# Expert stages: deeper unroll of the token-tile pipeline, with the matching expert-table padding and input-semaphore wait

A Trainium2 kernel in raw Bass, reviewed for correctness before it was run.

## The reference

~~~python
import numpy as np
import jax
import jax.numpy as jnp
def _softmax(x, axis=-1):
    return jax.nn.softmax(x, axis=axis)
def _gelu(x):
    return jax.nn.gelu(x, approximate=True)
def _silu(x):
    return jax.nn.silu(x)
def _sigmoid(x):
    return jax.nn.sigmoid(x)
def _layernorm(x, axis=-1, eps=1e-05):
    m = jnp.mean(x, axis=axis, keepdims=True)
    v = jnp.var(x, axis=axis, keepdims=True)
    return (x - m) / jnp.sqrt(v + eps)
def _scatter_add(tgt, idx, src, axis=0):
    return tgt.at[idx].add(src)
def _segment_sum(src, seg, n):
    return jax.ops.segment_sum(src, seg, n)
kernel_name = 'mk_prb_d2_jaxref_r8_dec247'
def setup_inputs(seed: int=0):
    np.random.seed(seed)
    _w = jnp.asarray
    def _L0_attn_setup():
        import jax, jax.numpy as jnp
        import numpy as np
        E2M1_GRID = jnp.array([0.0, 0.5, 1.0, 1.5, 2.0, 3.0, 4.0, 6.0], dtype=jnp.float32)
        E2M1_MIDS = (E2M1_GRID[1:] + E2M1_GRID[:-1]) / 2.0
        FP4_MAX = 6.0
        FP8_E4M3_MAX = 448.0
        def nvfp4_quant_dequant(w):
            O, I = w.shape
            w16 = w.reshape(O, I // 128, 8, 16)
            amax128 = jnp.max(jnp.abs(w16), axis=(-2, -1))
            outer = amax128 / (FP4_MAX * FP8_E4M3_MAX)
            outer = jnp.where(outer > 0, outer, 1.0)
            amax16 = jnp.max(jnp.abs(w16), axis=-1)
            inner = amax16 / FP4_MAX / outer[..., None]
            inner = inner.astype(jnp.float8_e4m3fn).astype(jnp.float32)
            scale = outer[..., None] * inner
            safe = jnp.where(scale > 0, scale, 1.0)[..., None]
            code = w16 / safe
            a = jnp.abs(code)
            idx = jnp.searchsorted(E2M1_MIDS, a)
            q = E2M1_GRID[idx] * jnp.sign(code)
            return (q * scale[..., None]).reshape(O, I)
        key = jax.random.key(seed)
        k0, k1, k2 = jax.random.split(key, 3)
        B, S, H = (2, 256, 256)
        hidden_states = jax.random.normal(k0, (B, S, H), dtype=jnp.float32)
        w_qkv = jax.random.normal(k1, (3 * H, H), dtype=jnp.float32) * 0.023
        w_o = jax.random.normal(k2, (H, H), dtype=jnp.float32) * 0.023
        w_qkv = nvfp4_quant_dequant(w_qkv)
        w_o = nvfp4_quant_dequant(w_o)
        return {'hidden_states': hidden_states, 'w_qkv': w_qkv, 'w_o': w_o}
    _L0_attn_in = _L0_attn_setup()
    def _L0_ffn_setup():
        import jax, jax.numpy as jnp
        import numpy as np
        TOP_K = 2
        key = jax.random.key(seed)
        k0, k1, k2, k3 = jax.random.split(key, 4)
        B, S, D, E, H = (4, 128, 256, 16, 128)
        x = jax.random.normal(k0, (B, S, D), jnp.float32) * 0.02
        Wg = jax.random.normal(k1, (E, D), jnp.float32) * 0.02
        balance_bias = jnp.zeros((E,), jnp.float32)
        W1 = jax.random.normal(k2, (E, D, H), jnp.float32) * 0.02
        W2 = jax.random.normal(k3, (E, H, D), jnp.float32) * 0.02
        return {'x': x, 'Wg': Wg, 'balance_bias': balance_bias, 'W1': W1, 'W2': W2}
    _L0_ffn_in = _L0_ffn_setup()
    def _L1_attn_setup():
        import jax, jax.numpy as jnp
        import numpy as np
        D_MODEL = 256
        key = jax.random.key(seed)
        kx, kw, kb = jax.random.split(key, 3)
        B, T, D = (4, 512, D_MODEL)
        x = jax.random.normal(kx, (B, T, D), dtype=jnp.float32)
        scale = 1.0 / np.sqrt(D)
        W = jax.random.uniform(kw, (D, 3 * D), dtype=jnp.float32, minval=-scale, maxval=scale)
        b = jax.random.uniform(kb, (3 * D,), dtype=jnp.float32, minval=-scale, maxval=scale)
        return {'x': x, 'W': W, 'b': b}
    _L1_attn_in = _L1_attn_setup()
    def _L1_ffn_setup():
        import jax, jax.numpy as jnp
        import numpy as np
        TOP_K = 4
        key = jax.random.key(seed)
        ks = jax.random.split(key, 8)
        B, S, D, E, H, HS = (2, 256, 256, 16, 128, 512)
        scaled = lambda k, shape, fan: jax.random.normal(k, shape, jnp.float32) * fan ** (-0.5)
        return {'x': jax.random.normal(ks[0], (B, S, D), jnp.float32), 'w_router': scaled(ks[1], (D, E), D), 'we1': scaled(ks[2], (E, D, H), D), 'we3': scaled(ks[3], (E, D, H), D), 'we2': scaled(ks[4], (E, H, D), H), 'ws1': scaled(ks[5], (D, HS), D), 'ws3': scaled(ks[6], (D, HS), D), 'ws2': scaled(ks[7], (HS, D), HS)}
    _L1_ffn_in = _L1_ffn_setup()
    _d = {'L0_attn_hidden_states': _L0_attn_in['hidden_states'], 'L0_attn_w_qkv': _L0_attn_in['w_qkv'], 'L0_attn_w_o': _L0_attn_in['w_o'], 'L0_ffn_Wg': _L0_ffn_in['Wg'], 'L0_ffn_balance_bias': _L0_ffn_in['balance_bias'], 'L0_ffn_W1': _L0_ffn_in['W1'], 'L0_ffn_W2': _L0_ffn_in['W2'], 'L1_attn_W': _L1_attn_in['W'], 'L1_attn_b': _L1_attn_in['b'], 'L1_ffn_w_router': _L1_ffn_in['w_router'], 'L1_ffn_we1': _L1_ffn_in['we1'], 'L1_ffn_we3': _L1_ffn_in['we3'], 'L1_ffn_we2': _L1_ffn_in['we2'], 'L1_ffn_ws1': _L1_ffn_in['ws1'], 'L1_ffn_ws3': _L1_ffn_in['ws3'], 'L1_ffn_ws2': _L1_ffn_in['ws2']}
    _x0 = _d['L0_attn_hidden_states']
    _d['L0_attn_hidden_states'] = jax.random.normal(jax.random.fold_in(jax.random.key(seed), 1), (1, 2048, 256), dtype=_x0.dtype)
    del _x0
    return _d
def reference(L0_attn_hidden_states, L0_attn_w_qkv, L0_attn_w_o, L0_ffn_Wg, L0_ffn_balance_bias, L0_ffn_W1, L0_ffn_W2, L1_attn_W, L1_attn_b, L1_ffn_w_router, L1_ffn_we1, L1_ffn_we3, L1_ffn_we2, L1_ffn_ws1, L1_ffn_ws3, L1_ffn_ws2):
    def _L0_attn_ref(hidden_states, w_qkv, w_o):
        import jax, jax.numpy as jnp
        import numpy as np
        E2M1_GRID = jnp.array([0.0, 0.5, 1.0, 1.5, 2.0, 3.0, 4.0, 6.0], dtype=jnp.float32)
        E2M1_MIDS = (E2M1_GRID[1:] + E2M1_GRID[:-1]) / 2.0
        FP4_MAX = 6.0
        FP8_E4M3_MAX = 448.0
        def nvfp4_quant_dequant(w):
            O, I = w.shape
            w16 = w.reshape(O, I // 128, 8, 16)
            amax128 = jnp.max(jnp.abs(w16), axis=(-2, -1))
            outer = amax128 / (FP4_MAX * FP8_E4M3_MAX)
            outer = jnp.where(outer > 0, outer, 1.0)
            amax16 = jnp.max(jnp.abs(w16), axis=-1)
            inner = amax16 / FP4_MAX / outer[..., None]
            inner = inner.astype(jnp.float8_e4m3fn).astype(jnp.float32)
            scale = outer[..., None] * inner
            safe = jnp.where(scale > 0, scale, 1.0)[..., None]
            code = w16 / safe
            a = jnp.abs(code)
            idx = jnp.searchsorted(E2M1_MIDS, a)
            q = E2M1_GRID[idx] * jnp.sign(code)
            return (q * scale[..., None]).reshape(O, I)
        B, S, H = hidden_states.shape
        num_heads = 16
        head_dim = H // num_heads
        qkv = jnp.einsum('bsh,oh->bso', hidden_states, w_qkv)
        qkv = qkv.reshape(B, S, 3, num_heads, head_dim)
        qkv = jnp.transpose(qkv, (2, 0, 3, 1, 4))
        q, k, v = (qkv[0], qkv[1], qkv[2])
        scale = 1.0 / jnp.sqrt(jnp.float32(head_dim))
        scores = jnp.einsum('bhqd,bhkd->bhqk', q, k) * scale
        causal = jnp.tril(jnp.ones((S, S), dtype=bool))
        scores = jnp.where(causal, scores, jnp.finfo(scores.dtype).min)
        probs = jax.nn.softmax(scores, axis=-1)
        attn = jnp.einsum('bhqk,bhkd->bhqd', probs, v)
        attn = jnp.transpose(attn, (0, 2, 1, 3)).reshape(B, S, H)
        return jnp.einsum('bsh,oh->bso', attn, w_o)
    def _L0_ffn_ref(x, Wg, balance_bias, W1, W2):
        import jax, jax.numpy as jnp
        import numpy as np
        TOP_K = 2
        B, S, D = x.shape
        E = Wg.shape[0]
        xf = x.reshape(-1, D)
        T = xf.shape[0]
        gate_logits = xf @ Wg.T
        gate_scores = jax.nn.sigmoid(gate_logits + balance_bias)
        topk_scores, topk_idx = jax.lax.top_k(gate_scores, TOP_K)
        topk_scores = topk_scores / (topk_scores.sum(-1, keepdims=True) + 1e-06)
        combine = jnp.zeros((T, E), xf.dtype).at[jnp.arange(T)[:, None], topk_idx].add(topk_scores)
        h = jax.nn.silu(jnp.einsum('td,edh->teh', xf, W1))
        out = jnp.einsum('teh,te,ehd->td', h, combine, W2)
        return out.reshape(B, S, D)
    def _L1_attn_ref(x, W, b):
        import jax, jax.numpy as jnp
        import numpy as np
        D_MODEL = 256
        qkv = x @ W + b
        q, k, v = jnp.split(qkv, 3, axis=-1)
        qn = q / jnp.linalg.norm(q, axis=1, keepdims=True)
        kn = k / jnp.linalg.norm(k, axis=1, keepdims=True)
        kv = jnp.sum(kn * v, axis=1, keepdims=True)
        return qn * kv
    def _L1_ffn_ref(x, w_router, we1, we3, we2, ws1, ws3, ws2):
        import jax, jax.numpy as jnp
        import numpy as np
        TOP_K = 4
        B, S, D = x.shape
        T = B * S
        E = w_router.shape[1]
        xt = x.reshape(T, D)
        probs = jax.nn.softmax(xt @ w_router, axis=-1)
        top_w, top_i = jax.lax.top_k(probs, TOP_K)
        top_w = top_w / jnp.sum(top_w, axis=-1, keepdims=True)
        cw = jnp.zeros((T, E), xt.dtype).at[jnp.arange(T)[:, None], top_i].add(top_w)
        g = jax.nn.silu(jnp.einsum('td,edh->teh', xt, we1)) * jnp.einsum('td,edh->teh', xt, we3)
        g = g * cw[:, :, None]
        moe_out = jnp.einsum('teh,ehd->td', g, we2)
        shared = jax.nn.silu(xt @ ws1) * (xt @ ws3) @ ws2
        k = TOP_K
        out = shared / (k + 1) + moe_out * (k / (k + 1))
        return out.reshape(B, S, D)
    x = L0_attn_hidden_states
    xn = _layernorm(x, axis=-1)
    x = x + _L0_attn_ref(xn, L0_attn_w_qkv, L0_attn_w_o) + _L0_ffn_ref(xn, L0_ffn_Wg, L0_ffn_balance_bias, L0_ffn_W1, L0_ffn_W2)
    xn = _layernorm(x, axis=-1)
    x = x + _L1_attn_ref(xn, L1_attn_W, L1_attn_b) + _L1_ffn_ref(xn, L1_ffn_w_router, L1_ffn_we1, L1_ffn_we3, L1_ffn_we2, L1_ffn_ws1, L1_ffn_ws3, L1_ffn_ws2)
    return x
_drawn_inputs = setup_inputs
def setup_inputs(seed=0):
    import zlib
    import numpy as np
    out = dict(_drawn_inputs(seed))
    spreads = {'L0_ffn_balance_bias': (0.0, 1.703)}
    factors = {'L0_attn_w_qkv': 4.097,
     'L0_attn_w_o': 4.103,
     'L1_attn_b': 8.0,
     'L0_ffn_Wg': 4.732,
     'L0_ffn_W1': 3.829,
     'L0_ffn_W2': 3.702}
    for name, (base, spread) in spreads.items():
        noise = np.random.default_rng([zlib.crc32(name.encode()), seed]).standard_normal(out[name].shape)
        drawn = base * np.exp(spread * noise) if base else spread * noise
        out[name] = jnp.asarray(drawn.astype(out[name].dtype))
    for name, factor in factors.items():
        out[name] = (out[name] * factor).astype(out[name].dtype)
    return out
~~~

## The kernel before

This version passed the check below.

Parts that the change does not touch are left out, as marked.

~~~python
from contextlib import ExitStack
import concourse.bass as bass
from concourse import mybir
ALU = mybir.AluOpType
ACT = mybir.ActivationFunctionType
F32 = mybir.dt.float32
BF16 = mybir.dt.bfloat16
I32 = mybir.dt.int32
U32 = mybir.dt.uint32
AX_X = mybir.AxisListType.X
P = 128
S = 2048
D = 256
T = S // P
KH = D // P
CH = 512
C = S // CH
TC = CH // P
NH = 16
HD = D // NH
HG = 4
NG = NH // HG
E = 16
HID = 128
HS = 512
TOP0, TOP1 = 2, 4
NT0 = S * TOP0 // P + E - 1
NT1 = S * TOP1 // P + E - 1
EPAD = 8
EPS = 1e-5
NEG = -1e30
PARTS = 3
Q_PART = [0, 0, 0, 1, 1, 2]
K_PART = [0, 1, 2, 0, 1, 0]
TERMS = len(Q_PART)
KROWS = TERMS * HD
MDMA = PARTS
MROWS = KROWS + PARTS
# ... lines 39 to 49 left out
class Memory:
    def __init__(self, nc, ctx):
        self.nc, self.ctx = nc, ctx
    def sb(self, name, shape, dt=F32):
        return self.ctx.enter_context(self.nc.sbuf_tensor(name, shape, dt))
    def ps(self, name, shape, dt=F32):
        return self.ctx.enter_context(self.nc.psum_tensor(name, shape, dt))
    def sem(self, name):
        return self.ctx.enter_context(self.nc.semaphore(name))
    def scratch(self, name, shape, dt=F32):
        return self.nc.dram_tensor(name, shape, dt, kind="Internal").ap()
# ... lines 61 to 81 left out
def route(dve, step, r, scores, top, tiles, eps, factor, masks_ready, ranks_ready, slots_ready):
# ... lines 83 to 126 left out
    dve.tensor_copy(r["slot"][:, 0:top, :], r["slotf"][:, 0:top, :]).then_inc(slots_ready, 1)
    step.then(dve.tensor_tensor(r["ended"][:, 0:tiles, :], r["end"][0:1, :].unsqueeze(1).to_broadcast([1, tiles, E]),
                                r["iota_t"][0:1, 0:tiles].unsqueeze(2).to_broadcast([1, tiles, E]), ALU.is_le))
    step.then(dve.tensor_reduce(r["tilef"][:, 0:tiles], r["ended"][:, 0:tiles, :], AX_X, ALU.add))
    step.then(dve.tensor_scalar(r["tilef"][:, 0:tiles], r["tilef"][:, 0:tiles], float(E - 1), None, ALU.min))
    dve.tensor_copy(r["tile_e"][:, EPAD:EPAD + tiles], r["tilef"][:, 0:tiles]).then_inc(slots_ready, 1)
def route_ranks(pe, r, masks_ready, ranks_ready):
    pe.wait_ge(masks_ready, 1)
# ... lines 135 to 137 left out
def stage_project(nc, m, a):
    with ExitStack() as ctx:
# ... lines 140 to 155 left out
        r["ps_rank"], r["ps_count"] = ps_r[:, 0, :], ps_r[:, 1, :]
        x_in = [l.sem(f"a_x_in{c}") for c in range(C)]
        w_in = l.sem("a_w_in")
        g_in = l.sem("a_g_in")
# ... lines 160 to 175 left out
        def _(sp):
            for c in range(C):
                sp.dma_start(m.x[:, c * TC:(c + 1) * TC, :],
                             a["x"][0, c * CH:(c + 1) * CH, :].rearrange("(i p) d -> p i d", p=P)).then_inc(x_in[c], 16)
            sp.wait_ge(zero_ready, 1)
            for buf, tiles in ((m.xd0, NT0), (m.xd1, NT1)):
                flat = buf.rearrange("(p j) d -> p (j d)", p=P)
                for at in range(0, tiles * D, 2048):
# ... lines 184 to 193 left out
        def _(pool):
# ... lines 195 to 210 left out
            step(pool.memset(m.v_all[:, :, :, :], 0.0))
            step(pool.memset(m.r["tile_e"][:, :], 0))
            step.sync()
            step(pool.tensor_scalar(m.mask_f[:, :], m.before_f[:, :], NEG, None, ALU.mult))
# ... lines 215 to 217 left out
            for n in range(4 * C):
# ... lines 219 to 221 left out
                pool.tensor_tensor(parts[:, n % 2, 2, :], rest[:, n % 2, :], parts[:, n % 2, 1, :],
                                   ALU.subtract).then_inc(low_ready, 1)
            pool.wait_ge(cleared, 16 * sum(-(-t * D // 2048) for t in (NT0, NT1)))
            pool.wait_ge(slots_ready, 1)
            for k in range(TOP0):
# ... lines 227 to 244 left out
                    act.wait_ge(qk_done, n + 1)
                    if n >= 2:
                        act.wait_ge(parts_out[n % 2], 16 * (n // 2))
                    act.copy(parts[:, n % 2, 0, :], ps_qk[n % 2][:, :]).then_inc(high_ready, 1)
            act.wait_ge(logit_ready, 1)
            act.activation(scores[:, :, :], scores[:, :, :], ACT.Exp, scale=-1.0).then_inc(exp_ready, 1)
        @block.vector
        def _(dve):
            step = Steps(dve, step_sem)
            for c in range(C):
                dve.wait_ge(x_in[c], 16)
                norm_chunk(dve, step, m.x, xn, stat, c, std_wanted, std_ready)
                step.sync()
                dve.sem_inc(xn_ready, 1)
                if c == 0:
                    dve.wait_ge(consts, 1)
                    step(dve.tensor_copy(m.ident16[:, :], m.ident[:, :]))
                    step(dve.tensor_copy(m.ones16[:, :], m.ones_f[:, :]))
                    step(dve.tensor_copy(m.before16[:, :], m.before_f[:, :]))
                    step(dve.tensor_copy(m.mask16[:, :], m.mask_f[:, :]))
            for c in range(C):
                for n in range(4 * c, 4 * c + 4):
                    dve.wait_ge(high_ready, n + 1)
                    if n >= 2:
                        dve.wait_ge(low_ready, n - 1)
                    dve.tensor_tensor(rest[:, n % 2, :], ps_qk[n % 2][:, :], parts[:, n % 2, 0, :],
                                      ALU.subtract).then_inc(rest_ready, 1)
                for i in range(c * TC, (c + 1) * TC):
                    dve.wait_ge(v_done, i + 1)
                    dve.tensor_copy(m.v_all[:, i, :, 0:HD],
                                    ps_v[i % 2][:, :].rearrange("p (h d) -> p h d", d=HD)).then_inc(v_copied, 1)
            dve.wait_ge(b_in, 16)
            dve.wait_ge(l_done, T)
            dve.tensor_tensor(scores[:, :, :], ps_l[:, :, :], bias[:, :].unsqueeze(1).to_broadcast([P, T, E]),
                              ALU.add).then_inc(logit_ready, 1)
            dve.wait_ge(exp_ready, 1)
            step.then(dve.tensor_scalar(scores[:, :, :], scores[:, :, :], 1.0, None, ALU.add))
            step.then(dve.reciprocal(scores[:, :, :], scores[:, :, :]))
            route(dve, step, r, scores, TOP0, NT0, 1e-6, 1.0, masks_ready, ranks_ready, slots_ready)
        @block.tensor
        def _(pe):
            pe.wait_ge(consts, 1)
            for c in range(C):
                pe.wait_ge(xn_ready, c + 1)
                for i in range(c * TC, (c + 1) * TC):
                    if i >= 2:
                        pe.wait_ge(xt_ready, i - 1)
                    for k in range(KH):
                        mm = pe.transpose(ps_t[i % 2][:, k, :], xn[:, i, k * P:(k + 1) * P], m.ident[:, :])
                    mm.then_inc(t_done, 1)
                if c == 0:
                    pe.wait_ge(w_in, 16)
                    pe.wait_ge(g_in, 16)
                pe.wait_ge(xt_ready, (c + 1) * TC)
                for n in range(4 * c, 4 * c + 4):
                    if n >= 2:
                        pe.wait_ge(rest_ready, n - 1)
                    for k in range(KH):
                        mm = pe.matmul(ps_qk[n % 2][:, :], wqkv[:, k, (n % 4) * P:(n % 4 + 1) * P],
                                       xt[:, k, c * CH:(c + 1) * CH], start=(k == 0), stop=(k == KH - 1))
                    mm.then_inc(qk_done, 1)
                for i in range(c * TC, (c + 1) * TC):
                    if i >= 2:
                        pe.wait_ge(v_copied, i - 1)
                    for k in range(KH):
                        mm = pe.matmul(ps_v[i % 2][:, :], xt[:, k, i * P:(i + 1) * P], wqkv[:, k, 2 * D:3 * D],
                                       start=(k == 0), stop=(k == KH - 1))
                    mm.then_inc(v_done, 1)
                    for k in range(KH):
                        mm = pe.matmul(ps_l[:, i, :], xt[:, k, i * P:(i + 1) * P], wg[:, k, :],
                                       start=(k == 0), stop=(k == KH - 1))
                    mm.then_inc(l_done, 1)
            route_ranks(pe, r, masks_ready, ranks_ready)
def common(nc, m):
    m.x = m.sb("x_res", [P, T, D])
    m.ident = m.sb("ident", [P, P])
    m.ident16 = m.sb("ident16", [P, P], BF16)
    m.ones_f = m.sb("ones_f", [P, P])
    m.ones16 = m.sb("ones16", [P, P], BF16)
    m.before_f = m.sb("before_f", [P, P])
    m.before16 = m.sb("before16", [P, P], BF16)
    m.mask_f = m.sb("mask_f", [P, P])
    m.mask16 = m.sb("mask16", [P, P], BF16)
    m.iota_i = m.sb("iota_i", [P, P], I32)
    m.iota_f = m.sb("iota_f", [P, P])
    m.within = m.sb("within", [P, E * T])
    m.stat = {"bn": m.sb("bn", [P, T, 6]), "mv": m.sb("mv", [P, T, 2]), "var": m.sb("var", [P, T]),
              "std": m.sb("std", [P, T]), "tmp": m.sb("ln_tmp", [P, T])}
    m.r = {
        "best": m.sb("best", [P, T, 8]), "arg": m.sb("arg", [P, T, 8], U32), "argf": m.sb("argf", [P, T, 8]),
        "hot": m.sb("hot", [P, TOP1, T, E]), "any": m.sb("any", [P, T, E]), "any16": m.sb("any16", [P, T, E], BF16),
        "sum": m.sb("top_sum", [P, T]), "weight": m.sb("weight", [P, T, TOP1]),
        "count": m.sb("count", [P, E, T]), "before": m.sb("before", [P, E, T]), "total": m.sb("total", [P, E]),
        "total_i": m.sb("total_i", [P, E], I32), "end": m.sb("end", [P, E]),
        "slotf": m.sb("slotf", [P, TOP1, T]), "slot": m.sb("slot", [P, TOP1, T], U32),
        "ended": m.sb("ended", [1, NT1, E]), "tilef": m.sb("tilef", [1, NT1]), "tile_e": m.sb("tile_e", [1, EPAD + NT1 + EPAD], I32),
        "iota_e": m.iota_f[:, 0:E].unsqueeze(1), "iota_t": m.iota_f, "ones_e": m.ones_f[:, 0:E],
        "within": m.within, "before16": m.before16, "ones16": m.ones16,
    }
    m.xd0 = m.scratch("xd0", [NT0 * P, D])
    m.xd1 = m.scratch("xd1", [NT1 * P, D])
    m.yd0 = m.scratch("yd0", [NT0 * P, D])
    m.yd1 = m.scratch("yd1", [NT1 * P, D])
    m.qk_parts = m.scratch("qk_parts", [PARTS, 2 * D, S], BF16)
def attention_plan():
    def exps(g, c):
        return [("exp", g, c, k, pair) for k in range(TC * (c + 1)) for pair in range(HG // 2)]
    def maxes(g, c):
        out = []
        for i in range(TC):
            for j in range(c):
                out += [("max", g, c, [(h, i, j, CH)]) for h in range(HG)]
            w = (i + 1) * P
            per = CH // w
            per = 4 if per >= 4 else 2 if per >= 2 else 1
            out += [("max", g, c, [(h, i, c, w) for h in range(h0, h0 + per)]) for h0 in range(0, HG, per)]
        return out
    def lead(chunks):
        units = []
        for n, (g, c) in enumerate(chunks):
            mine = maxes(g, c)
            if n:
                mine.insert(min(4, len(mine)), ("turn", *chunks[n - 1]))
            units += mine
        return units + [("turn", *chunks[-1])]
    plan = lead([(0, 0), (0, 1)])
    for g in range(NG):
        for now, ahead in (([(g, 0), (g, 1)], [(g, 2)]), ([(g, 2)], [(g, 3)]),
                           ([(g, 3)], [(g + 1, 0), (g + 1, 1)] if g + 1 < NG else [])):
            e = [u for gc in now for u in exps(*gc)]
            s = lead(ahead) if ahead else []
            done = 0
            for n, u in enumerate(e):
                plan.append(u)
                upto = min(len(s) - 1, int((n + 1) / (0.85 * len(e)) * (len(s) - 1))) if s else 0
                if n >= 0.92 * len(e) or n == len(e) - 1:
                    upto = len(s)
                plan += s[done:upto]
                done = max(done, upto)
    return plan
def stage_attention(nc, m):
    plan = attention_plan()
    exps = [u for u in plan if u[0] == "exp"]
    rows = [u for u in plan if u[0] != "exp"]
    turns = [u for u in plan if u[0] == "turn"]
    with ExitStack() as ctx:
        l = Memory(nc, ctx)
        qs = [l.sb(f"qs{b}", [MROWS, C, HG, CH], BF16) for b in range(2)]
        ks = [l.sb(f"ks{b}", [MROWS, HG, S], BF16) for b in range(2)]
        NPB = 4
        probs = l.sb("probs", [P, NPB, 2, CH])
        part_max = [l.sb(f"part_max{b}", [P, HG, TC, C]) for b in range(2)]
        neg_max = l.sb("neg_max", [P, HG * TC])
        max_rest = l.sb("max_rest", [HG * TC, P])
        max_parts = [l.sb(f"max_parts{b}", [HG * TC, PARTS, P], BF16) for b in range(2)]
        ps_st = [l.ps(f"ps_st{b}", [P, 2, CH]) for b in range(2)]
        NSM = 3
        ps_max = [l.ps(f"ps_max{b}", [P, CH]) for b in range(NSM)]
        ps_o = l.ps("ps_o", [P, CH])
        stack_in = [l.sem(f"b_stack_in{b}") for b in range(2)]
        rows_in = [l.sem(f"b_rows_in{b}") for b in range(2)]
        ones_ready = l.sem("b_ones_ready")
        st_done, exp_done, pv_done = l.sem("b_st_done"), l.sem("b_exp_done"), l.sem("b_pv_done")
        o_copied = l.sem("b_o_copied")
        max_done, max_used = l.sem("b_max_done"), l.sem("b_max_used")
        neg_ready, parts_ready = l.sem("b_neg_ready"), l.sem("b_parts_ready")
        step_sem = l.sem("b_dve")
        block = ctx.enter_context(nc.Block())
        def last_exp(g, c):
            return max(n for n, u in enumerate(exps) if u[1:3] == (g, c)) + 1
        @block.sync
        def _(sp):
            for g in range(NG):
                if g >= 2:
                    sp.wait_ge(pv_done, last_exp(g - 2, C - 1))
                for t in range(TERMS):
                    rows_of = slice(t * HD, (t + 1) * HD)
                    src = m.qk_parts[K_PART[t], D + g * HG * HD:D + (g + 1) * HG * HD, :]
                    sp.dma_start(ks[g % 2][rows_of, :, :],
                                 src.rearrange("(h d) t -> d h t", d=HD)).then_inc(stack_in[g % 2], 16)
                    src = m.qk_parts[Q_PART[t], g * HG * HD:(g + 1) * HG * HD, :]
                    for c in range(C):
                        sp.dma_start(qs[g % 2][rows_of, c, :, :],
                                     src[:, c * CH:(c + 1) * CH].rearrange("(h d) t -> d h t", d=HD)
                                     ).then_inc(stack_in[g % 2], 16)
        @block.gpsimd
        def _(pool):
            for b in range(2):
                pool.memset(ks[b][KROWS:MROWS, :, :], 1.0).then_inc(ones_ready, 1)
            for n, (_, g, c) in enumerate(turns):
                pool.wait_ge(parts_ready, n + 1)
# ... lines 436 to 560 left out
                    mm.then_inc(max_done, 1)
                    state["row"] += 1
            while state["pv"] < len(exps):
                values()
def stage_output(nc, m, a):
    with ExitStack() as ctx:
        l = Memory(nc, ctx)
        wo = l.sb("wo", [P, KH, D])
        rec = l.sb("rec", [P, 2, NH])
        heads = l.sb("heads", [P, 2, NH, HD])
        heads_t = l.sb("heads_t", [P, 2, KH, P])
        ps_o = [l.ps(f"ps_oo{b}", [P, NG, P]) for b in range(2)]
        ps_h = [l.ps(f"ps_h{b}", [P, KH, P]) for b in range(2)]
        ps_w = [l.ps(f"ps_w{b}", [P, D]) for b in range(2)]
        w_in, turned, rec_ready = l.sem("c_w_in"), l.sem("c_turned"), l.sem("c_rec_ready")
        heads_ready, back, back_copied = l.sem("c_heads_ready"), l.sem("c_back"), l.sem("c_back_copied")
        w_done, added = l.sem("c_w_done"), l.sem("c_added")
        block = ctx.enter_context(nc.Block())
        @block.sync
        def _(sp):
            sp.dma_start(wo[:, :, :], a["w_o_t"].rearrange("(k p) o -> p k o", p=P)).then_inc(w_in, 16)
        @block.scalar
        def _(act):
            for i in range(T):
                act.wait_ge(back, i + 1)
                if i >= 2:
                    act.wait_ge(w_done, i - 1)
                act.copy(heads_t[:, i % 2, :, :], ps_h[i % 2][:, :, :]).then_inc(back_copied, 1)
        @block.vector
        def _(dve):
            def normalize(i):
                dve.wait_ge(turned, i + 1)
                if i >= 2:
                    dve.wait_ge(back, i - 1)
                    dve.wait_ge(heads_ready, i - 1)
                by_head = ps_o[i % 2][:, :, :].rearrange("p g (h w) -> p (g h) w", w=32)
                dve.reciprocal(rec[:, i % 2, :], by_head[:, :, HD]).then_inc(rec_ready, 1)
                dve.wait_ge(rec_ready, i + 1)
                dve.tensor_tensor(heads[:, i % 2, :, :], by_head[:, :, 0:HD],
                                  rec[:, i % 2, :].unsqueeze(2).to_broadcast([P, NH, HD]),
                                  ALU.mult).then_inc(heads_ready, 1)
            def add(i):
                dve.wait_ge(w_done, i + 1)
                dve.tensor_tensor(m.x[:, i, :], ps_w[i % 2][:, :], m.x[:, i, :], ALU.add).then_inc(added, 1)
            for i in range(T + 2):
                if i < T:
                    normalize(i)
                if i >= 2:
                    add(i - 2)
        @block.tensor
        def _(pe):
            pe.wait_ge(w_in, 16)
            for i in range(T + 2):
                if i < T:
                    if i >= 2:
                        pe.wait_ge(heads_ready, i - 1)
                    for g in range(NG):
                        mm = pe.transpose(ps_o[i % 2][:, g, :], m.o_t[:, g, i * P:(i + 1) * P], m.ident[:, :])
                    mm.then_inc(turned, 1)
                if 1 <= i <= T:
                    j = i - 1
                    pe.wait_ge(heads_ready, j + 1)
                    if j >= 2:
                        pe.wait_ge(back_copied, j - 1)
                    for k in range(KH):
                        mm = pe.transpose(ps_h[j % 2][:, k, :],
                                          heads[:, j % 2, k * NH // KH:(k + 1) * NH // KH, :].rearrange("p h d -> p (h d)"),
                                          m.ident[:, :])
                    mm.then_inc(back, 1)
                if i >= 2:
                    j = i - 2
                    pe.wait_ge(back_copied, j + 1)
                    if j >= 2:
                        pe.wait_ge(added, j - 1)
                    for k in range(KH):
                        mm = pe.matmul(ps_w[j % 2][:, :], heads_t[:, j % 2, k, :], wo[:, k, :],
                                       start=(k == 0), stop=(k == KH - 1))
                    mm.then_inc(w_done, 1)
def rolled(eng, lag, tiles, unroll, tick, ahead=lambda j: None):
    start = -(-(lag + 2) // unroll) * unroll
    stop = start + (tiles - start) // unroll * unroll
    for j in range(start):
        if j % unroll == 0:
            ahead(j)
        tick(j, j % unroll)
    with eng.Fori(start, stop, unroll) as j:
        ahead(j)
        for u in range(unroll):
            tick(j + u, u)
    for j in range(stop, tiles + lag):
        if j % unroll == 0:
            ahead(j)
        tick(j, j % unroll)
def stage_experts(nc, m, name, xd, yd, tiles, top, gated, w1_dram, w2_dram):
    W1 = (2 if gated else 1) * HID
    U = 4
    with ExitStack() as ctx:
        l = Memory(nc, ctx)
        w1 = l.sb(f"{name}_w1", [P, KH, E, W1])
        w2 = l.sb(f"{name}_w2", [P, E, D])
        xs = l.sb(f"{name}_xs", [P, U, D])
        xs_t = l.sb(f"{name}_xs_t", [P, 2, KH, P])
        act_out = l.sb(f"{name}_act", [P, 2, HID])
        hid = l.sb(f"{name}_hid", [P, 2, HID])
        hid_t = l.sb(f"{name}_hid_t", [P, 2, P])
        ys = l.sb(f"{name}_ys", [P, 2, D])
        yg = l.sb(f"{name}_yg", [P, 2, top, D])
        ps_x = [l.ps(f"{name}_ps_x{b}", [P, KH, P]) for b in range(2)]
        ps_h = [l.ps(f"{name}_ps_h{b}", [P, W1]) for b in range(2)]
        ps_g = [l.ps(f"{name}_ps_g{b}", [P, P]) for b in range(2)]
        ps_y = [l.ps(f"{name}_ps_y{b}", [P, D]) for b in range(2)]
        w1_in, w2_in = l.sem(f"{name}_w1_in"), l.sem(f"{name}_w2_in")
        x_in = [l.sem(f"{name}_x_in{b}") for b in range(U)]
        y_out = [l.sem(f"{name}_y_out{b}") for b in range(2)]
        gathered = [l.sem(f"{name}_gathered{b}") for b in range(2)]
        x_turned, x_copied = l.sem(f"{name}_x_turned"), l.sem(f"{name}_x_copied")
        h_done, act_done, hid_ready = l.sem(f"{name}_h_done"), l.sem(f"{name}_act_done"), l.sem(f"{name}_hid_ready")
        g_turned, g_copied = l.sem(f"{name}_g_turned"), l.sem(f"{name}_g_copied")
        y_done, y_copied = l.sem(f"{name}_y_done"), l.sem(f"{name}_y_copied")
        summed = l.sem(f"{name}_summed")
        block = ctx.enter_context(nc.Block())
        def there(j):
            return not isinstance(j, int) or 0 <= j < tiles
        def since(j, n):
            return not isinstance(j, int) or j >= n
        @block.sync
        def _(sp):
            def tick(j, u):
                if there(j):
                    if since(j, U):
                        sp.wait_ge(x_turned, j - (U - 1))
                    sp.dma_start(xs[:, u, :], xd[bass.ds(j * P, P), :]).then_inc(x_in[u], 16)
                k = j - 2 * U
                if there(k):
                    sp.wait_ge(y_copied, k + 1)
                    sp.dma_start(yd[bass.ds(k * P, P), :], ys[:, u % 2, :]).then_inc(y_out[u % 2], 16)
            rolled(sp, 2 * U, tiles, U, tick)
        @block.scalar
        def _(act):
            act.dma_start(w1[:, :, :, :], w1_dram.rearrange("(k p) (e h) -> p k e h", p=P, e=E)).then_inc(w1_in, 16)
            act.dma_start(w2[:, :, :], w2_dram.rearrange("e p d -> p e d")).then_inc(w2_in, 16)
            def tick(j, u):
                if there(j):
                    b = u % 2
                    act.wait_ge(x_turned, j + 1)
                    if since(j, 2):
                        act.wait_ge(h_done, j - 1)
                    act.copy(xs_t[:, b, :, :], ps_x[b][:, :, :]).then_inc(x_copied, 1)
                j = j - 1
                if there(j):
                    b = (u - 1) % 2
                    act.wait_ge(h_done, j + 1)
                    out = act_out if gated else hid
                    if since(j, 2):
                        act.wait_ge(hid_ready if gated else g_turned, j - 1)
                    act.activation(out[:, b, :], ps_h[b][:, 0:HID], ACT.Silu).then_inc(act_done, 1)
            rolled(act, 1, tiles, U, tick)
        @block.vector
        def _(dve):
            def tick(j, u):
                if gated and there(j - 1):
                    b = (u - 1) % 2
                    dve.wait_ge(act_done, j)
                    if since(j - 1, 2):
                        dve.wait_ge(g_turned, j - 2)
                    dve.tensor_tensor(hid[:, b, :], ps_h[b][:, HID:2 * HID], act_out[:, b, :],
                                      ALU.mult).then_inc(hid_ready, 1)
                if there(j - 2):
                    b = u % 2
                    dve.wait_ge(g_turned, j - 1)
                    if since(j - 2, 2):
                        dve.wait_ge(y_done, j - 3)
                    dve.tensor_copy(hid_t[:, b, :], ps_g[b][:, :]).then_inc(g_copied, 1)
                if there(j - 3):
                    b = (u - 3) % 2
                    dve.wait_ge(y_done, j - 2)
                    if since(j - 3, 2):
                        dve.wait_ge(y_out[b], (j - 3 - b) * 8)
                    dve.tensor_copy(ys[:, b, :], ps_y[b][:, :]).then_inc(y_copied, 1)
            rolled(dve, 3, tiles, U, tick)
            for i in range(T):
                dve.wait_ge(gathered[i % 2], 16 * top * (i // 2 + 1))
                for k in range(top):
                    dve.scalar_tensor_tensor(m.x[:, i, :], yg[:, i % 2, k, :], m.r["weight"][:, i, k:k + 1],
                                             m.x[:, i, :], ALU.mult, ALU.add).then_inc(summed, 1)
                    dve.wait_ge(summed, i * top + k + 1)
        @block.gpsimd
        def _(pool):
            for b in range(2):
                pool.wait_ge(y_out[b], 16 * ((tiles + 1 - b) // 2))
            for i in range(T):
                if i >= 2:
                    pool.wait_ge(summed, (i - 1) * top)
                for k in range(top):
                    pool.indirect_dma_start(out=yg[:, i % 2, k, :], out_offset=None, in_=yd,
                                            in_offset=bass.IndirectOffsetOnAxis(m.r["slot"][:, k, i:i + 1], 0)
                                            ).then_inc(gathered[i % 2], 16)
        @block.tensor
        def _(pe):
            pe.wait_ge(w1_in, 16)
            pe.wait_ge(w2_in, 16)
            experts = []
            def load_experts(j):
                experts[:] = nc.values_load_multi_w_load_instructions(
                    m.r["tile_e"][0:1, bass.ds(j + (EPAD - U), 2 * U)], engines=[mybir.EngineType.PE], min_val=0,
                    max_val=E - 1)[1]
            def tick(j, u):
                if there(j):
                    b = u % 2
                    pe.wait_ge(x_in[u], (j - u) * 4 + 16)
                    if since(j, 2):
                        pe.wait_ge(x_copied, j - 1)
                    for k in range(KH):
                        mm = pe.transpose(ps_x[b][:, k, :], xs[:, u, k * P:(k + 1) * P], m.ident[:, :])
                    mm.then_inc(x_turned, 1)
                if there(j - 1):
                    b = (u - 1) % 2
                    e = experts[U + u - 1]
                    pe.wait_ge(x_copied, j)
                    if since(j - 1, 2):
                        pe.wait_ge(hid_ready if gated else act_done, j - 2)
                    for k in range(KH):
                        mm = pe.matmul(ps_h[b][:, :], xs_t[:, b, k, :], w1[:, k, bass.ds(e, 1), :],
                                       start=(k == 0), stop=(k == KH - 1))
                    mm.then_inc(h_done, 1)
                if there(j - 2):
                    b = u % 2
                    pe.wait_ge(hid_ready if gated else act_done, j - 1)
                    if since(j - 2, 2):
                        pe.wait_ge(g_copied, j - 3)
                    pe.transpose(ps_g[b][:, :], hid[:, b, :], m.ident[:, :]).then_inc(g_turned, 1)
                if there(j - 3):
                    b = (u - 3) % 2
                    e = experts[U + u - 3]
                    pe.wait_ge(g_copied, j - 2)
                    if since(j - 3, 2):
                        pe.wait_ge(y_copied, j - 4)
                    pe.matmul(ps_y[b][:, :], hid_t[:, b, :], w2[:, bass.ds(e, 1), :],
                              start=True, stop=True).then_inc(y_done, 1)
            rolled(pe, 3, tiles, U, tick, load_experts)
def stage_second(nc, m, a):
    with ExitStack() as ctx:
        l = Memory(nc, ctx)
        DP = D + 1
        xn = l.sb("xn2", [P, T, DP])
        xt = l.sb("xt2", [P, KH, S])
        w = l.sb("w_attn", [P, KH, 3 * D])
        wr = l.sb("w_router", [P, KH, E])
        ws1 = l.sb("ws1", [P, KH, HS])
        ws3 = l.sb("ws3", [P, KH, HS])
        ws2 = l.sb("ws2", [P, HS // P, D])
        bias = l.sb("bias_qkv", [P, 3 * D])
        scores = l.sb("scores2", [P, T, E])
        peak = l.sb("peak", [P, T])
        gram = l.sb("gram", [P, KH, DP])
        sums = l.sb("sums", [P, KH, P])
        prod = l.sb("prod", [P, KH, 3 * D])
        square = l.sb("square", [P, 2 * D])
        root = l.sb("root", [P, 2 * D])
        kv = l.sb("kv", [P, D])
        t1, t2 = l.sb("t1", [P, 2 * D]), l.sb("t2", [P, D])
        wq = l.sb("wq", [P, KH, D])
        bq = l.sb("bq", [P, D])
        gate = l.sb("gate", [P, CH])
        hid = l.sb("hid_s", [P, HS // P, S])
        ps_t = [l.ps(f"ps_t2{b}", [P, CH]) for b in range(2)]
        ps_g = [l.ps(f"ps_gram{b}", [P, DP]) for b in range(KH)]
        ps_l = l.ps("ps_l2", [P, T, E])
        ps_ab = [l.ps(f"ps_ab{b}", [P, CH]) for b in range(2)]
        ps_o = l.ps("ps_o2", [P, 2, D])
        stat, r = m.stat, dict(m.r)
        w_in, b_in, s_in = l.sem("e_w_in"), l.sem("e_b_in"), l.sem("e_s_in")
        std_wanted, std_ready, step_sem = l.sem("e_std_wanted"), l.sem("e_std_ready"), l.sem("e_dve")
        ones_ready = l.sem("e_ones_ready")
        xn_ready, t_done, xt_ready, l_done = l.sem("e_xn_ready"), l.sem("e_t_done"), l.sem("e_xt_ready"), l.sem("e_l_done")
        logit_ready, exp_ready = l.sem("e_logit_ready"), l.sem("e_exp_ready")
        masks_ready, ranks_ready, slots_ready = l.sem("e_masks_ready"), l.sem("e_ranks_ready"), l.sem("e_slots_ready")
        dispatched = l.sem("e_dispatched")
        gram_done, gram_copied = l.sem("e_gram_done"), l.sem("e_gram_copied")
        gw_done, prod_ready, norms_done = l.sem("e_gw_done"), l.sem("e_prod_ready"), l.sem("e_norms_done")
        square_ready, root_ready, wq_ready = l.sem("e_square_ready"), l.sem("e_root_ready"), l.sem("e_wq_ready")
        a_done, gate_ready, b_done, hid_ready = l.sem("e_a_done"), l.sem("e_gate_ready"), l.sem("e_b_done"), l.sem("e_hid_ready")
        o_done, o_added = l.sem("e_o_done"), l.sem("e_o_added")
        r["ps_rank"], r["ps_count"] = ps_o[:, 0, :], ps_o[:, 1, :]
        block = ctx.enter_context(nc.Block())
        units = [(c, s) for c in range(C) for s in range(HS // P)]
        @block.sync
        def _(sp):
            sp.dma_start(w[:, :, :], a["w_attn"].rearrange("(k p) o -> p k o", p=P)).then_inc(w_in, 16)
            sp.dma_start(wr[:, :, :], a["w_router"].rearrange("(k p) e -> p k e", p=P)).then_inc(w_in, 16)
            sp.dma_start(bias[:, :], a["b_attn"].unsqueeze(0).to_broadcast([P, 3 * D])).then_inc(b_in, 16)
            sp.dma_start(ws1[:, :, :], a["ws1"].rearrange("(k p) o -> p k o", p=P)).then_inc(s_in, 16)
            sp.dma_start(ws3[:, :, :], a["ws3"].rearrange("(k p) o -> p k o", p=P)).then_inc(s_in, 16)
            sp.dma_start(ws2[:, :, :], a["ws2"].rearrange("(k p) o -> p k o", p=P)).then_inc(s_in, 16)
        @block.gpsimd
        def _(pool):
            pool.memset(xn[:, :, D:DP], 1.0).then_inc(ones_ready, 1)
            pool.wait_ge(slots_ready, 1)
            for k in range(TOP1):
                for i in range(T):
                    pool.indirect_dma_start(out=m.xd1, out_offset=bass.IndirectOffsetOnAxis(r["slot"][:, k, i:i + 1], 0),
                                            in_=xn[:, i, 0:D], in_offset=None).then_inc(dispatched, 16)
            pool.wait_ge(dispatched, 16 * TOP1 * T)
        @block.scalar
        def _(act):
# ... lines 866 to 886 left out
        def _(dve):
# ... lines 888 to 899 left out
            step.then(dve.tensor_tensor(scores[:, :, :], scores[:, :, :],
                                        peak[:, :].unsqueeze(2).to_broadcast([P, T, E]), ALU.mult))
            route(dve, step, r, scores, TOP1, NT1, 0.0, TOP1 / (TOP1 + 1), masks_ready, ranks_ready, slots_ready)
            dve.wait_ge(gram_copied, KH)
            for k in range(KH):
# ... lines 905 to 1032 left out
def two_layers(nc, a, out):
    with ExitStack() as ctx:
# ... lines 1035 to 1044 left out
        stage_second(nc, m, a)
        stage_experts(nc, m, "moe1", m.xd1, m.yd1, NT1, TOP1, True, a["we13"], a["we2"])
        stage_store(nc, m, out)
def kernel(L0_attn_hidden_states, L0_attn_w_qkv, L0_attn_w_o, L0_ffn_Wg, L0_ffn_balance_bias, L0_ffn_W1, L0_ffn_W2,
# ... lines 1049 to 1064 left out
    a = {name: nc.dram_tensor(f"in_{name}", v.shape, mybir.dt.from_np(v.dtype), kind="ExternalInput").ap()
         for name, v in arrays.items()}
    out = nc.dram_tensor("out", (1, S, D), F32, kind="ExternalOutput").ap()
# ... lines 1068 to 1071 left out
~~~

## The change

The mixture-of-experts stages stream 128-token tiles through a rolled software pipeline. The change raises the unroll from four to eight, so that eight input tiles can be in flight, there are fewer loop back-edges, and the PE fetches sixteen expert numbers at once instead of eight. The expert table is padded further at its end for the wider fetch, and the input wait is written in terms of the unroll so that each of the eight slots counts its own loads.

~~~diff
--- before.py
+++ after.py
@@ -336,9 +336,9 @@
         "sum": m.sb("top_sum", [P, T]), "weight": m.sb("weight", [P, T, TOP1]),
         "count": m.sb("count", [P, E, T]), "before": m.sb("before", [P, E, T]), "total": m.sb("total", [P, E]),
         "total_i": m.sb("total_i", [P, E], I32), "end": m.sb("end", [P, E]),
         "slotf": m.sb("slotf", [P, TOP1, T]), "slot": m.sb("slot", [P, TOP1, T], U32),
-        "ended": m.sb("ended", [1, NT1, E]), "tilef": m.sb("tilef", [1, NT1]), "tile_e": m.sb("tile_e", [1, EPAD + NT1 + EPAD], I32),
+        "ended": m.sb("ended", [1, NT1, E]), "tilef": m.sb("tilef", [1, NT1]), "tile_e": m.sb("tile_e", [1, EPAD + NT1 + 2 * EPAD], I32),
         "iota_e": m.iota_f[:, 0:E].unsqueeze(1), "iota_t": m.iota_f, "ones_e": m.ones_f[:, 0:E],
         "within": m.within, "before16": m.before16, "ones16": m.ones16,
     }
     m.xd0 = m.scratch("xd0", [NT0 * P, D])
@@ -652,9 +652,9 @@
             ahead(j)
         tick(j, j % unroll)
 def stage_experts(nc, m, name, xd, yd, tiles, top, gated, w1_dram, w2_dram):
     W1 = (2 if gated else 1) * HID
-    U = 4
+    U = 8
     with ExitStack() as ctx:
         l = Memory(nc, ctx)
         w1 = l.sb(f"{name}_w1", [P, KH, E, W1])
         w2 = l.sb(f"{name}_w2", [P, E, D])
@@ -766,9 +766,9 @@
                     max_val=E - 1)[1]
             def tick(j, u):
                 if there(j):
                     b = u % 2
-                    pe.wait_ge(x_in[u], (j - u) * 4 + 16)
+                    pe.wait_ge(x_in[u], (j - u) * (16 // U) + 16)
                     if since(j, 2):
                         pe.wait_ge(x_copied, j - 1)
                     for k in range(KH):
                         mm = pe.transpose(ps_x[b][:, k, :], xs[:, u, k * P:(k + 1) * P], m.ident[:, :])
~~~

## The check

The check is the build for the chip, then a run in the instruction-level simulator with its race detector on. The run must end, and the outputs must be finite and agree with the reference within bounds. The ways it can end:

A. it passes
B. a data race: two accesses to the same memory (SBUF, PSUM or DRAM) that nothing orders, a PSUM bank conflict among them
C. a semaphore race: a wait that different increments can meet, or an increment or clear that is not ordered with a wait and can change what the wait sees
D. deadlock or hang: instructions wait on each other for ever, whether the build finds the cycle, the simulator stops, or the run times out
E. NaN or inf turns up in an output or on the way
F. wrong values: finite, but they differ from the reference by more than the check allows
G. a read of memory that was never written or still holds another tile's data, or an access out of bounds
H. the build refuses the kernel: no space, an operand or instruction that the hardware rules do not allow, or a check of the builder such as low-precision accumulation
I. the chip stops the program with an error

## The review, before the run

`U` sets the slots of `xs` and `x_in` and the waits that go with them, the width of the expert fetch, the loop bounds, and the SP store lag `k = j - 2 * U`. Each is checked below.

**Expert table.** NT0 = 47 and NT1 = 79. The fetch is `bass.ds(j + (EPAD - U), 2 * U)`, now `ds(j, 16)`. For 79 tiles the PE has start 8 and stop 72, with epilogue fetches at 72 and 80. The last fetch ends at 96, and the table now has 8 + 79 + 16 = 103 entries. The pool memset covers all of it, so the padding is not unwritten. `experts[U + u - 1]` and `experts[U + u - 3]` resolve to tiles j-1 and j-3. Safe.

**Input semaphores.** Slot u receives tiles u, u+8, and so on, at 16 each. The wait `(j - u) * (16 // U) + 16` gives 16n + 16 for trip n. Correct. Reuse of `xs[:, u]` waits for `x_turned >= j - 7`, which means tile j-8 has been transposed. Correct.

**Parity buffers.** `u % 2`, `(u - 1) % 2` and `(u - 3) % 2` still follow tile parity because U is even. `y_out[b] >= (j - 3 - b) * 8` counts stores by parity and does not depend on U. Safe.

**Space.** `xs` grows from 4 KiB to 8 KiB per partition. Beside `w1` (32 KiB when gated) and `w2` (16 KiB) this is small. PSUM use is unchanged, and four more semaphores are no concern. Sixteen PE registers per fetch is the only build question. Liveness is short, so a refusal looks unlikely.

**SP order against the two-slot `ys`.** This place deserves the least trust. In each tick SP first waits on `x_turned` and loads tile j. Only then does it store tile j - 2U, which is now tile j-16. Trace `moe0`:

- SP issues loads 0 to 7 freely. Loads 8 to 15 need `x_turned` from 1 to 8. At j = 16 it needs `x_turned >= 9`, and the store of tile 0 comes after that wait.
- DVE tick 5 copies `hid_t` for tile 3, making `g_copied` 4. It then reaches the `ys` copy of tile 2, which waits for `y_out[0] >= 16`. That is the store of tile 0. DVE stops with `y_copied` = 2.
- PE tick 6 completes: its y matmul for tile 3 needs `g_copied >= 4` and `y_copied >= 2`.
- PE tick 7 transposes tile 7, making `x_turned` 8. It reaches the y matmul of tile 4, which needs `g_copied >= 5` and `y_copied >= 3`. DVE must pass the copy of tile 2 to give either. PE stops.
- The transpose of tile 8 is the first act of PE tick 8, so `x_turned` stays at 8.

SP waits for 9, PE waits for DVE, DVE waits for tile 0's store, and that store sits behind SP's own wait. The cycle is closed, and ACT cannot break it.

At U = 4 the same point is j = 8, where SP needs only `x_turned >= 5`. PE can reach 8 before any store, so the store of tile 0 was issued in time. The input lookahead and the store lag both grew with U, while `ys` kept two slots. The allowance of eight turned tiles is one short.

The values never depend on data, so this happens on every run, in the prologue (SP's start is 24) of the first expert stage. Before that stage only the size of `tile_e` has changed, so no earlier race or wrong value is expected.

**Numerics.** Arithmetic is untouched.

Chances: A 3%, B 1%, C 1%, D 88%, E 0.5%, F 1%, G 1%, H 4%, I 0.5%.

Forecast: D

## The result

The version deadlocked.

~~~text
DeadlockException: Deadlock detected!
simulate(): machine quiescent with 6 timeline(s) still parked — deadlock:
  core 0 I-8062: parked on SemWait { wait: SyncWait { sync_type: semaphore, id: 169, ant_name: Some("moe0_x_turned"), wait_mode: sem_ge_imm, wait_value: Some(9), wait_reg: None }, receive_overhead_ns: 0 }
  core 0 I-8388: parked on SemWait { wait: SyncWait { sync_type: semaphore, id: 169, ant_name: Some("moe0_x_turned"), wait_mode: sem_ge_reg, wait_value: None, wait_reg: Some("Activation_tmp_8384") }, receive_overhead_ns: 4 }
  core 0 I-8517: parked on SemWait { wait: SyncWait { sync_type: semaphore, id: 165, ant_name: Some("moe0_y_out0"), wait_mode: sem_ge_imm, wait_value: Some(16), wait_reg: None }, receive_overhead_ns: 7 }
  core 0 I-8519: parked on DeviceAcquire { device: Engine { engine: DVE, component: WAIT_STAGE }, role: OTHER, parts: DeviceParts { mask: 65535, mode: 0 } }
  core 0 I-8755: parked on SemWait { wait: SyncWait { sync_type: semaphore, id: 165, ant_name: Some("moe0_y_out0"), wait_mode: sem_ge_imm, wait_value: Some(384), wait_reg: None }, receive_overhead_ns: 8 }
  core 0 I-9206: parked on SemWait { wait: SyncWait { sync_type: semaphore, id: 175, ant_name: Some("moe0_g_copied"), wait_mode: sem_ge_imm, wait_value: Some(5), wait_reg: None }, receive_overhead_ns: 12 }
  Core 0: PE waits for DVE, DVE waits for SP, SP waits for PE.
  The program has branches, so an instruction said to be still to come may never run.
  Core 0: PE is stuck at I-9206 (EventSemaphore, just before kernel.py:798): moe0_g_copied (Sem175) is 4 and must be >= 5. DVE I-8520 (TensorCopy, kernel.py:733) would add 1, but comes 2 instructions after I-8517, where DVE is stuck; 18 more instructions would add to it.
  Core 0: DVE is stuck at I-8517 (TensorCopy, kernel.py:739): moe0_y_out0 (Sem165) is 0 and must be >= 16. SP I-8064 (DMACopy, kernel.py:696) would add 16, but comes 1 instruction after I-8062, where SP is stuck; 19 more instructions would add to it.
  Core 0: SP is stuck at I-8062 (DMACopy, kernel.py:692): moe0_x_turned (Sem169) is 8 and must be >= 9. PE I-9377 (Matmult, kernel.py:774) would add 1, but comes 42 instructions after I-9206, where PE is stuck; 14 more instructions would add to it.
  Core 0: ACT is stuck at I-8388 (RegisterAlu, just before kernel.py:708): moe0_x_turned (Sem169) is 8 and must be >= 9. PE I-9377 (Matmult, kernel.py:774) would add 1, but comes 42 instructions after I-9206, where PE is stuck; 14 more instructions would add to it.
[cut]
~~~

## The repair

A later version passed the same check. Against the failing version:

~~~diff
--- before.py
+++ after.py
@@ -647,37 +647,37 @@
         ahead(j)
         for u in range(unroll):
             tick(j + u, u)
     for j in range(stop, tiles + lag):
         if j % unroll == 0:
             ahead(j)
         tick(j, j % unroll)
 def stage_experts(nc, m, name, xd, yd, tiles, top, gated, w1_dram, w2_dram):
     W1 = (2 if gated else 1) * HID
-    U = 8
+    U = 4
     with ExitStack() as ctx:
         l = Memory(nc, ctx)
         w1 = l.sb(f"{name}_w1", [P, KH, E, W1])
         w2 = l.sb(f"{name}_w2", [P, E, D])
         xs = l.sb(f"{name}_xs", [P, U, D])
         xs_t = l.sb(f"{name}_xs_t", [P, 2, KH, P])
         act_out = l.sb(f"{name}_act", [P, 2, HID])
         hid = l.sb(f"{name}_hid", [P, 2, HID])
         hid_t = l.sb(f"{name}_hid_t", [P, 2, P])
-        ys = l.sb(f"{name}_ys", [P, 2, D])
+        ys = l.sb(f"{name}_ys", [P, U, D])
         yg = l.sb(f"{name}_yg", [P, 2, top, D])
         ps_x = [l.ps(f"{name}_ps_x{b}", [P, KH, P]) for b in range(2)]
         ps_h = [l.ps(f"{name}_ps_h{b}", [P, W1]) for b in range(2)]
         ps_g = [l.ps(f"{name}_ps_g{b}", [P, P]) for b in range(2)]
         ps_y = [l.ps(f"{name}_ps_y{b}", [P, D]) for b in range(2)]
         w1_in, w2_in = l.sem(f"{name}_w1_in"), l.sem(f"{name}_w2_in")
         x_in = [l.sem(f"{name}_x_in{b}") for b in range(U)]
-        y_out = [l.sem(f"{name}_y_out{b}") for b in range(2)]
+        y_out = [l.sem(f"{name}_y_out{b}") for b in range(U)]
         gathered = [l.sem(f"{name}_gathered{b}") for b in range(2)]
         x_turned, x_copied = l.sem(f"{name}_x_turned"), l.sem(f"{name}_x_copied")
         h_done, act_done, hid_ready = l.sem(f"{name}_h_done"), l.sem(f"{name}_act_done"), l.sem(f"{name}_hid_ready")
         g_turned, g_copied = l.sem(f"{name}_g_turned"), l.sem(f"{name}_g_copied")
         y_done, y_copied = l.sem(f"{name}_y_done"), l.sem(f"{name}_y_copied")
         summed = l.sem(f"{name}_summed")
         block = ctx.enter_context(nc.Block())
         def there(j):
             return not isinstance(j, int) or 0 <= j < tiles
@@ -687,19 +687,19 @@
         def _(sp):
             def tick(j, u):
                 if there(j):
                     if since(j, U):
                         sp.wait_ge(x_turned, j - (U - 1))
                     sp.dma_start(xs[:, u, :], xd[bass.ds(j * P, P), :]).then_inc(x_in[u], 16)
                 k = j - 2 * U
                 if there(k):
                     sp.wait_ge(y_copied, k + 1)
-                    sp.dma_start(yd[bass.ds(k * P, P), :], ys[:, u % 2, :]).then_inc(y_out[u % 2], 16)
+                    sp.dma_start(yd[bass.ds(k * P, P), :], ys[:, u, :]).then_inc(y_out[u], 16)
             rolled(sp, 2 * U, tiles, U, tick)
         @block.scalar
         def _(act):
             act.dma_start(w1[:, :, :, :], w1_dram.rearrange("(k p) (e h) -> p k e h", p=P, e=E)).then_inc(w1_in, 16)
             act.dma_start(w2[:, :, :], w2_dram.rearrange("e p d -> p e d")).then_inc(w2_in, 16)
             def tick(j, u):
                 if there(j):
                     b = u % 2
                     act.wait_ge(x_turned, j + 1)
@@ -728,32 +728,33 @@
                 if there(j - 2):
                     b = u % 2
                     dve.wait_ge(g_turned, j - 1)
                     if since(j - 2, 2):
                         dve.wait_ge(y_done, j - 3)
                     dve.tensor_copy(hid_t[:, b, :], ps_g[b][:, :]).then_inc(g_copied, 1)
                 if there(j - 3):
                     b = (u - 3) % 2
                     dve.wait_ge(y_done, j - 2)
-                    if since(j - 3, 2):
-                        dve.wait_ge(y_out[b], (j - 3 - b) * 8)
-                    dve.tensor_copy(ys[:, b, :], ps_y[b][:, :]).then_inc(y_copied, 1)
+                    to = (u - 3) % U
+                    if since(j - 3, U):
+                        dve.wait_ge(y_out[to], (j - 3 - to) * (16 // U))
+                    dve.tensor_copy(ys[:, to, :], ps_y[b][:, :]).then_inc(y_copied, 1)
             rolled(dve, 3, tiles, U, tick)
             for i in range(T):
                 dve.wait_ge(gathered[i % 2], 16 * top * (i // 2 + 1))
                 for k in range(top):
                     dve.scalar_tensor_tensor(m.x[:, i, :], yg[:, i % 2, k, :], m.r["weight"][:, i, k:k + 1],
                                              m.x[:, i, :], ALU.mult, ALU.add).then_inc(summed, 1)
                     dve.wait_ge(summed, i * top + k + 1)
         @block.gpsimd
         def _(pool):
-            for b in range(2):
-                pool.wait_ge(y_out[b], 16 * ((tiles + 1 - b) // 2))
+            for b in range(U):
+                pool.wait_ge(y_out[b], 16 * len(range(b, tiles, U)))
             for i in range(T):
                 if i >= 2:
                     pool.wait_ge(summed, (i - 1) * top)
                 for k in range(top):
                     pool.indirect_dma_start(out=yg[:, i % 2, k, :], out_offset=None, in_=yd,
                                             in_offset=bass.IndirectOffsetOnAxis(m.r["slot"][:, k, i:i + 1], 0)
                                             ).then_inc(gathered[i % 2], 16)
         @block.tensor
         def _(pe):
~~~

## Which parts matter

Each of these was run through the same check:

- only the part of the repair at lines 656 to 656 (from `U = 8`) of the failing version: passed the check
- only the part of the repair at lines 666 to 666 (from `ys = l.sb(f"{name}_ys", [P, 2, D])`) of the failing version: deadlocked, as before
- only the part of the repair at lines 674 to 674 (from `y_out = [l.sem(f"{name}_y_out{b}") for b in range(2)]`) of the failing version: deadlocked, as before
- only the part of the repair at lines 696 to 696 (from `sp.dma_start(yd[bass.ds(k * P, P), :], ys[:, u % 2, :]).then_inc(y_out`) of the failing version: was refused by the build ("IndexError: index 2 for dimension 1 is out of range [0, 2) for [128, 2, 256]. Note bass does not support negative indexing. /   line 686, in stage_experts: @block.sync /   line 697, in _: rolled(sp, 2 * U, tiles, U, tick)")
- only the part of the repair at lines 737 to 739 (from `if since(j - 3, 2):`) of the failing version: was refused by the build ("IndexError: index 2 for dimension 1 is out of range [0, 2) for [128, 2, 256]. Note bass does not support negative indexing. /   line 718, in stage_experts: @block.vector /   line 741, in _: rolled(dve, 3, tiles, U, tick)")
- only the part of the repair at lines 749 to 750 (from `for b in range(2):`) of the failing version: was refused by the build ("IndexError: list index out of range /   line 1068, in kernel: two_layers(nc, a, out) /   line 1044, in two_layers: stage_experts(nc, m, "moe0", m.xd0, m.yd0, NT0, TOP0, False, a["w1"], a["w2"])")

## Why

**Lines that cause it.** `U = 8` raises two distances in the SP's `tick`. The load of tile j follows `sp.wait_ge(x_turned, j - (U - 1))`, and the store later in the same tick is for tile `k = j - 2 * U`. The output buffer `ys = l.sb(f"{name}_ys", [P, 2, D])` keeps two slots.

**Order on each engine, in `moe0`, counted from tile 0.**

- SP: loads 0 to 7 have no wait on `x_turned`, and loads 8 to 15 need 1 to 8. Tick 16 first waits for `x_turned >= 9` and loads tile 16. The store of tile 0 comes after that, in the same tick.
- DVE: tick 5 copies `hid_t` for tile 3 (`g_copied` = 4). It then waits for `y_out[0] >= (2 - 0) * 8 = 16` before copying tile 2 into `ys`. The next `hid_t` copy, tile 4, belongs to tick 6, after that wait.
- PE: tick 7 transposes tile 7 (`x_turned` = 8). Later in that tick the y matmul of tile 4 waits for `g_copied >= 5`. Tile 8's transpose comes after it, in tick 8.

So PE waits for DVE's `hid_t` copy, which stands behind DVE's wait for the store of tile 0. That store stands behind SP's wait for `x_turned` 9, which only PE's next tick can raise. The tool gives the same numbers: `moe0_g_copied` is 4 and must be >= 5, `moe0_y_out0` is 0 and must be >= 16, `moe0_x_turned` is 8 and must be >= 9.

ACT (tile 8's `x_turned` wait) and the pool wait are victims. The pool's 384 is `16 * ((47 + 1) // 2)`.

**General margin.** While there is a tile k + 2U to load, the store of tile k is issued only once `x_turned >= k + U + 1`. With N output slots and no store of tile k, DVE stops at tile k + N and PE stops after k + N + 6 transposes. The condition for avoiding this cycle is therefore U + 1 <= N + 6. With N = 2, U = 4 needs 5 of 8, and U = 8 needs 9 of 8.

**What the repair does.** Restoring `U = 4` alone passed, so it is the cure within this repair: SP's wait before the store of tile 0 becomes `x_turned >= 5`, which PE reaches without any store. It removes the cycle rather than hiding it, and it also gives up the deeper unroll.

The other lines give `ys` and `y_out` U slots and change the DVE wait, the SP store and the pool wait to match. They are not needed for the pass:

- The wider `ys` alone, at `U = 8`, deadlocked as before. The store and the copy still used two of its slots.
- The longer `y_out` list alone deadlocked for the same reason.
- The changed store alone, the changed DVE wait and copy alone, and the pool loop alone were refused by the build, because each indexes past two slots that had not been widened.

At `U = 4` they raise N from 2 to 4, which by the arithmetic adds two tiles of slack.

The `tile_e` padding and `(16 // U)` in the `x_in` wait are untouched by the repair and played no part. At `U = 4` the latter is again 4.

**Not settled.** All the output-slot lines together at `U = 8` were not run; by the arithmetic N = 8 satisfies the condition, and so does N = 3, though slots picked from `u`, as here, need an N that divides U. Placing the store before the load in SP's tick at `U = 8` also meets the bound, exactly with no slack, since store k then needs only `x_turned >= k + 8`; not run. Whether any of this changes speed is not shown.

## On a chip

It would very likely hang there too, because every link is a semaphore wait that later instructions of the same programs would have to satisfy, and no data or timing enters the count. The Trainium skill's "DMA: Bandwidth & Descriptors" says that a DMA's semaphore wait is held on the issuing sequencer before dispatch, so SP's store cannot pass its blocked load. "Debugging Trainium Hangs" names unsatisfiable semaphore waits as a cause of kernel hangs; no chip run is shown.

## The review in hindsight

The review was right in letter and in mechanism. The deciding step was to read SP's tick in code order, load wait before store, and to run DVE and PE forward by hand until each stopped: "DVE stops with `y_copied` = 2" and "`x_turned` stays at 8". Its three thresholds, `g_copied` 5, `y_out[0]` 16 and `x_turned` 9, are those the tool printed, and its comparison with `U = 4` gave the reason that the earlier version passed.

One detail goes unsaid beside "The transpose of tile 8 is the first act of PE tick 8", which is right of `tick` itself. The PE's start is 8, so the `Fori` body begins with `ahead(j)`, the expert fetch, before that transpose. This does not matter to the cycle, because both come after the blocked y matmul of tick 7.

The review gave the condition for this one U ("one short") rather than as a relation between U and the slots of `ys`. The relation would also have shown that three output slots would meet it on paper.

## What to carry to other kernels

When an unroll constant also sets how far a loader runs ahead and how late a store is issued, recount every cycle that passes through a buffer whose slot count did not grow with it. Write each in-order engine's ticks in code order, find where each stops if the first store never comes, and compare the counts reached with the count that the store waits behind. A shared queue that puts a load's wait in front of a store makes the store depend on that wait; here eight turned tiles were reachable and nine were asked for. When widening such a buffer, change its allocation, its semaphores and all their users together: three of the single parts were refused by the build, and two left the deadlock as it was.
